# A change to a kernel

A Trainium2 kernel in raw Bass. Each change is traced through the code before it is run; then its result is given, and at the end why.

## The inputs

The reference program's inputs, by name, type and shape:

~~~text
x: float32 [32, 64, 256]
ctx_2048: float32 [32, 64, 256]
mask_BxS2_bf1: bool [32, 64]
L0_xattn_ln1_w: float32 [256]
L0_xattn_ln1_b: float32 [256]
L0_xattn_q_w: float32 [256, 256]
L0_xattn_q_b: float32 [256]
L0_xattn_k_w: float32 [256, 256]
L0_xattn_k_b: float32 [256]
L0_xattn_v_w: float32 [256, 256]
L0_xattn_v_b: float32 [256]
L0_xattn_cproj_w: float32 [256, 256]
L0_xattn_cproj_b: float32 [256]
L0_xattn_ln2_w: float32 [256]
L0_xattn_ln2_b: float32 [256]
L0_xattn_fc_w: float32 [256, 1024]
L0_xattn_fc_b: float32 [1024]
L0_xattn_proj_w: float32 [1024, 256]
L0_xattn_proj_b: float32 [256]
~~~

## The kernel

This version passes the check below. Parts that the changes do not touch are left out, as marked.

~~~python
from contextlib import ExitStack
import numpy as np
import concourse.bass as bass
from concourse import mybir
F32 = mybir.dt.float32
F32R = mybir.dt.float32r
BF16 = mybir.dt.bfloat16
U8 = mybir.dt.uint8
ALU = mybir.AluOpType
ACT = mybir.ActivationFunctionType
AX = mybir.AxisListType
P = 128
B, S, D, H = 32, 64, 256, 16
HD = D // H
INNER = 4 * D
N = B * S
KC = D // P
MB = INNER // P
GT = 256
TT = GT // P
G = N // GT
BG = GT // S
HP = H // 2
EPS = 1e-5
SCALE = 1.0 / float(np.sqrt(np.float32(HD)))
MASKED = -(2.0 ** 100)
PARTS = 3
Q_SLOTS = (0, 0, 0, 1, 1, 2)
K_SLOTS = (0, 1, 2, 0, 1, 0)
MASK_ROW = HD * len(Q_SLOTS)
LOADS_Q = len(Q_SLOTS)
LOADS_K = len(K_SLOTS) + 1
FC_CHUNKS = MB // 2
LOOPED = False
PAIR_OF_ONES = float(np.array([0x3F803F80], np.uint32).view(np.float32)[0])
COLS = {"ln1_w": 0, "ln1_b": 2, "q_b": 4, "k_b": 6, "v_b": 8, "ln2_w": 10, "ln2_b": 12, "fc_b": 14}
N_COLS = 14 + MB
def head_pos(h):
    return (h % 8) * 2 + h // 8
class Group:
    def __init__(self, j, c):
        self.j, self.c = j, c
        self.slot = c % 2
    def count(self, per_group, k=0):
        const = per_group * self.c + k
        if isinstance(self.j, int):
            return 2 * per_group * self.j + const
        return self.j * (2 * per_group) + const
    def loads(self, per_load, before=0):
        const = per_load * (self.c // 2 + 1 - before)
        if isinstance(self.j, int):
            return per_load * self.j + const
        return self.j * per_load + const
    def start(self):
        return self.count(GT)
def wait(eng, sem, value):
    if isinstance(value, int) and value <= 0:
        return
    eng.wait_ge(sem, value)
def build(nc, x, ctx_t, mask, cols, cproj_b, proj_b, q_w, k_w, v_w, cproj_w, fc_w, proj_w, out):
# ... lines 61 to 64 left out
    with ExitStack() as stack:
        def sb(name, shape, dt=F32):
            return stack.enter_context(nc.sbuf_tensor(name, shape, dt))
        def psum(name, shape, dt=F32):
            return stack.enter_context(nc.psum_tensor(name, shape, dt))
        def sem(name):
            return stack.enter_context(nc.semaphore(name))
        names = ("q", "k", "v", "c")
        w_raw = {n: sb(f"w_raw_{n}", [P, KC, D]) for n in names}
        w_hi = {n: sb(f"w_hi_{n}", [P, KC, D], F32R) for n in names}
        w_lo = {n: sb(f"w_lo_{n}", [P, KC, D], F32R) for n in names}
        fc_raw = sb("fc_raw", [P, KC, INNER])
        fc_hi = sb("fc_hi", [P, KC, INNER], F32R)
        fc_lo = sb("fc_lo", [P, KC, INNER], F32R)
        proj_raw = sb("proj_raw", [P, MB, D])
        proj_hi = sb("proj_hi", [P, MB, D], F32R)
        proj_lo = sb("proj_lo", [P, MB, D], F32R)
        col = sb("col", [P, N_COLS])
# ... lines 83 to 110 left out
        q_stack = [sb(f"q_stack{s}", [P, H, GT], BF16) for s in range(2)]
        k_stack = [sb(f"k_stack{s}", [P, H, GT], BF16) for s in range(2)]
        v_bd = [sb(f"v_bd{s}", [P, BG, HP, 2, HD]) for s in range(2)]
# ... lines 114 to 140 left out
        bank5 = psum("bank5", [P, 2, 256])
        bank6 = psum("bank6", [P, 2, 256])
        bank7 = psum("bank7", [P, 2, KC, P])
        n_t_ps = bank4[0:PARTS * H, 0, 0:P]
        fc_bank = [bank4, bank5, bank4, bank5]
        w_loaded = {n: sem(f"w_loaded_{n}") for n in ("q", "k", "v", "c", "fc", "proj")}
# ... lines 147 to 159 left out
        stacks_set = [sem(f"stacks_set{s}") for s in range(2)]
        v_zeroed = sem("v_zeroed")
        mask_ready = sem("mask_ready")
        vb_repeated = sem("vb_repeated")
        w_high = sem("w_high")
        w_split = sem("w_split")
        bias_summed = sem("bias_summed")
        bias_ready = sem("bias_ready")
# ... lines 168 to 182 left out
        q_second = sem("q_second")
# ... lines 184 to 202 left out
        var1_made = sem("var1_made")
        z_made = sem("z_made")
        k_left = sem("k_left")
        q_left = sem("q_left")
# ... lines 207 to 216 left out
        rs1_made = sem("rs1_made")
# ... lines 218 to 221 left out
        q_third = sem("q_third")
        o_split = sem("o_split")
        block = stack.enter_context(nc.Block())
        def set_stack(eng, s, stacks, word):
            eng.memset(stacks[s][MASK_ROW:P, :, :].rearrange("p h t -> p (h t)").bitcast(F32), word) \
               .then_inc(stacks_set[s], 1)
        def first_full(c):
            return c.c == 0 and isinstance(c.j, int)
        def mlp_out(t, last):
            return bank7[:, 0, :, :].rearrange("p k t -> p (k t)") if t and last else bank6[:, t, :]
        def run_steps(eng, first_step, step, first=3, last=G - 2):
            first_step(Group(0, 0))
            step(Group(0, 1), Group(0, 0), None)
            for i in range(1, first):
                step(Group(0, i + 1), Group(0, i), Group(0, i - 1))
            if LOOPED:
                with eng.Fori(0, (last - first + 1) // 2) as j:
                    for c in range(2):
                        step(Group(j, c + first + 1), Group(j, c + first), Group(j, c + first - 1))
            else:
                for i in range(first, last + 1):
                    step(Group(0, i + 1), Group(0, i), Group(0, i - 1))
            for i in range(last + 1, G + 1):
                step(Group(0, i + 1) if i + 1 < G else None, Group(0, i) if i < G else None, Group(0, i - 1))
        @block.sync
        def _(sp):
            def stack_up(g, name, slots, stacks, stacked, made):
                for k in range(PARTS):
                    sp.wait_ge(made[k], g.count(1, 1))
                    for n in range(len(slots)):
                        if slots[n] == k:
                            sp.dma_start(stacks[g.slot][HD * n:HD * (n + 1), :, :]
                                         .rearrange("r (h m) t -> r h (m t)", m=KC),
                                         part[name, k][:].rearrange("p m t -> p (m t)")) \
                              .then_inc(stacked[g.slot], 16)
            def stack_mask(g):
                sp.dma_start(k_stack[g.slot][MASK_ROW:MASK_ROW + 1, :, :],
                             mask_row[0:1, bass.ds(g.start(), GT)].unsqueeze(1).broadcast_to([1, H, GT])) \
                  .then_inc(k_stacked[g.slot], 16)
            def stack_k(g):
                stack_up(g, "k", K_SLOTS, k_stack, k_stacked, (k_lead, k_second, k_third))
            def stack_q(g):
                stack_up(g, "q", Q_SLOTS, q_stack, q_stacked, (q_lead, q_second, q_third))
            def first_step(a):
                stack_k(a)
                sp.wait_ge(stacks_set[0], 1)
                sp.wait_ge(mask_ready, 1)
                stack_mask(a)
                stack_q(a)
            def step(a, b, c, ahead=True):
                if a is not None:
                    if c is None:
                        sp.wait_ge(stacks_set[1], 2)
                    wait(sp, shifted, a.count(4, -4))
                    stack_mask(a)
                    stack_k(a)
                    stack_q(a)
                    if ahead:
                        load_x(Group(a.j, a.c + 1))
                        load_ctx(Group(a.j, a.c + 1))
                if c is not None and b is not None:
                    sp.wait_ge(y_made, c.count(1, 1))
                    sp.dma_start(out_rows[:, bass.ds(c.count(TT), TT), :], y[c.slot][:]).then_inc(stored[c.slot], 16)
                if b is None:
                    for t in range(TT):
                        sp.wait_ge(y_made, c.count(1, 1 + t))
                        sp.dma_start(out_rows[:, c.count(TT, t), :], y[c.slot][:, t, :]).then_inc(stored[c.slot], 16)
            def load_x(g):
                wait(sp, z_made, g.count(1, -1))
                wait(sp, xb_made, g.count(1, -1))
                sp.dma_start(x_in[g.slot][:], x_rows[:, bass.ds(g.count(TT), TT), :]).then_inc(x_loaded[g.slot], 16)
            def load_ctx(g):
                wait(sp, ctx_split, g.count(1, -1))
                sp.dma_start(ctx_in[g.slot][:],
                             ctx_v[:, :, bass.ds(g.start(), GT)]).then_inc(ctx_loaded[g.slot], 16)
            def load_w(name, dst, w):
                sp.dma_start(dst[:], w.rearrange("(k p) n -> p k n", p=P)).then_inc(w_loaded[name], 16)
# ... lines 299 to 327 left out
        def _(pool):
            gp = nc.gpsimd
            gp.memset(ident[:], 0.0).then_inc(idents_zeroed, 1)
            gp.memset(ident_b[:], 0.0).then_inc(idents_zeroed, 1)
            gp.memset(power[:], -0.5)
            pool.wait_ge(idents_zeroed, 2)
            for t in (ident, ident_b):
                gp.affine_select(out=t[:], in_=t[:], compare_op=ALU.not_equal, fill=1.0, base=0,
                                 pattern=[[-1, P]], channel_multiplier=1).then_inc(idents_ready, 1)
            def set_select():
                gp.memset(select[:], 0.0).then_inc(select_set, 1)
                for k in range(PARTS):
                    pool.wait_ge(select_set, 1 + k)
                    gp.affine_select(out=select[:], in_=select[:], compare_op=ALU.not_equal, fill=1.0, base=-H * k,
                                     pattern=[[-2, HP], [-1, 2], [0, S]], channel_multiplier=1) \
                      .then_inc(select_set, 1)
            def rest_of_ctx(a):
                pool.wait_ge(ctx_loaded[a.slot], a.loads(16))
                wait(pool, v_made, a.count(1))
                pool.wait_ge(ctx_high, a.count(1, 1))
                gp.tensor_tensor(ctx_lo[:], ctx_in[a.slot][:], ctx_hi[:].bitcast(F32),
                                 ALU.subtract).then_inc(ctx_split, 1)
            def scale_1(a):
                pool.wait_ge(var1_made, a.count(1, 1))
                wait(pool, z_made, a.count(1))
                gp.tensor_tensor(rs1[:], ve1[:], power[:], ALU.pow).then_inc(rs1_made, 1)
            def x_and_bias(a):
                pool.wait_ge(x_loaded[a.slot], a.loads(16))
                wait(pool, hid_made, a.count(2, -2))
                gp.tensor_tensor(xb[a.slot][:], x_in[a.slot][:],
                                 c_bias[:].unsqueeze(1).broadcast_to([P, TT, D]), ALU.add).then_inc(xb_made, 1)
            def first_step(a):
                pool.wait_ge(idents_ready, 2)
                scale_1(a)
                for s in range(2):
                    gp.memset(v_bd[s][:], 0.0).then_inc(v_zeroed, 1)
                third(a, "k", k_second, k_stacked, 16 * LOADS_K, k_third)
                pool.wait_ge(bias_ready, 2)
                x_and_bias(a)
                third(a, "q", q_second, q_stacked, 16 * LOADS_Q, q_third)
                set_select()
            def step(a, b, c):
                if a is not None:
                    rest_of_ctx(a)
                    scale_1(a)
                if c is not None and b is not None:
                    row_scale(c, 1)
                    keep_hidden(c, 1)
                if a is not None:
                    third(a, "k", k_second, k_stacked, 16 * LOADS_K, k_third)
                    x_and_bias(a)
                if b is not None:
                    rest_of_o(b, 0)
                if a is not None:
                    third(a, "q", q_second, q_stacked, 16 * LOADS_Q, q_third)
                if b is not None:
                    rest_of_o(b, 1)
                    row_scale(b, 0)
                    keep_hidden(b, 0)
                if b is not None and a is None:
                    row_scale(b, 1)
                    keep_hidden(b, 1)
            def third(g, n, second, stacked, per_load, made):
                pool.wait_ge(second, g.count(1, 1))
                before = Group(g.j, g.c - 1)
                if not (isinstance(g.j, int) and g.c == 0):
                    wait(pool, stacked[before.slot], before.loads(per_load))
                gp.tensor_tensor(part[n, 2][:], rest[n][:], part[n, 1][:], ALU.subtract).then_inc(made, 1)
            def row_scale(g, p):
                pool.wait_ge(var2_made, g.count(2, p + 1))
                gp.tensor_tensor(rs2[:, p:p + 1], ve2[:, p:p + 1], power[:, 0:1], ALU.pow).then_inc(rs2_made, 1)
            def keep_hidden(g, p):
                pool.wait_ge(hid_made, g.count(2, p + 1))
                if p == 0:
                    wait(pool, y_made, g.count(1, -1))
                gp.tensor_tensor(hb[g.slot][:, p, :], hid[:, p, :], pb_rows[:], ALU.add).then_inc(hb_made, 1)
            def rest_of_o(g, p):
                pool.wait_ge(o_high, g.count(2, p + 1))
                wait(pool, projected, g.count(2, p))
                gp.tensor_tensor(o_lo[:], o[:], o_hi[:].bitcast(F32), ALU.subtract).then_inc(o_split, 1)
            run_steps(pool, first_step, step)
        @block.scalar
        def _(act):
            sc = nc.scalar
            def fetch_table(func):
                sc.activation(table_scratch[:], power[0:1, 0:1], func)
            def lead(g, n, made, bank, bias, stacked, per_load, first):
                act.wait_ge(made, g.count(1, 1))
                before = Group(g.j, g.c - 1)
                if not (isinstance(g.j, int) and g.c == 0):
                    wait(act, stacked[before.slot], before.loads(per_load))
                for m in range(KC):
                    last = sc.activation(part[n, 0][:, m, :], bank[:, m, :], ACT.Identity, bias=bias[:, m:m + 1])
                last.then_inc(first, 1)
            def second(g, n, left, made):
                act.wait_ge(left, g.count(1, 1))
                sc.copy(part[n, 1][:], rest[n][:]).then_inc(made, 1)
            def keep_maxima(g, p):
                act.wait_ge(n_turned, g.count(2, p + 1))
                wait(act, shifted, g.count(4, 2 * p))
                sc.copy(n_t[:], n_t_ps).then_inc(n_kept, 1)
            def exp(g, p):
                wait(act, weighed, g.count(2, p - 1))
                for s in range(2):
                    act.wait_ge(shifted, g.count(4, 2 * p + s + 1))
                    sc.activation(probs[p][:, 4 * s:4 * s + 4, :, :],
                                  scores[:, s, :].rearrange("p (h b q) -> p h b q", h=4, b=2),
                                  ACT.Exp, scale=SCALE).then_inc(exped, 1)
            def o_lead(g, p):
                act.wait_ge(o_made, g.count(2, p + 1))
                wait(act, projected, g.count(2, p))
                sc.copy(o_hi[:], o[:]).then_inc(o_high, 1)
            def chunk(g, m):
                act.wait_ge(fc_made, g.count(4, m + 1))
                for h in range(2):
                    last = sc.activation(gelu[:, 2 * m + h, :], fc_bank[m][:, h, :], ACT.Gelu_apprx_tanh,
                                         bias=fc_bias[:, 2 * m + h:2 * m + h + 1])
                last.then_inc(gelued, 1)
            def high(dst, src, count):
                sc.copy(dst[:], src[:]).then_inc(count, 1)
            def high_of_ctx(a):
                act.wait_ge(ctx_loaded[a.slot], a.loads(16))
                wait(act, v_made, a.count(1))
                high(ctx_hi, ctx_in[a.slot], ctx_high)
            def keep_even_v(a, zeroed=False):
                act.wait_ge(v_made, a.count(1, 1))
                if zeroed:
                    act.wait_ge(v_zeroed, 2)
                wait(act, weighed, a.count(2, -2))
                for par in range(2):
                    last = sc.copy(
                        v_bd[a.slot][S * par:S * par + S, :, :, par, :]
                        .rearrange("p (t b) h d -> p t b h d", b=2)[:, :, 0, :, :],
                        bank6[0:S, :, :].rearrange("p t (h w d) -> p t h w d", w=2, d=HD)[:, :, :, par, :])
                last.then_inc(v_even_kept, 1)
            def high_of_z(a):
                act.wait_ge(z_turned, a.count(1, 1))
                wait(act, q_made, a.count(1))
                high(z_hi, bank1, z_high)
            def lead_k(a):
                lead(a, "k", k_made, bank0, col[:, COLS["k_b"]:COLS["k_b"] + KC], k_stacked, 16 * LOADS_K, k_lead)
            def lead_q(a):
                lead(a, "q", q_made, bank1, q_bias, q_stacked, 16 * LOADS_Q, q_lead)
            def first_step(a):
                act.wait_ge(w_loaded["k"], 16)
                high(w_hi["k"], w_raw["k"], w_high)
                high_of_ctx(a)
                act.wait_ge(w_loaded["q"], 16)
                act.wait_ge(col_loaded, 16)
                for k in range(KC):
                    w1 = col[:, COLS["ln1_w"] + k:COLS["ln1_w"] + k + 1]
                    last = sc.activation(w_hi["q"][:, k, :], w_raw["q"][:, k, :], ACT.Copy, scale=w1)
                last.then_inc(w_high, 1)
                act.wait_ge(w_loaded["v"], 16)
                high(w_hi["v"], w_raw["v"], w_high)
                lead_k(a)
                high_of_z(a)
                second(a, "k", k_left, k_second)
                act.wait_ge(bias_ready, 1)
                lead_q(a)
                second(a, "q", q_left, q_second)
                keep_even_v(a, zeroed=True)
                act.wait_ge(w_loaded["c"], 16)
                high(w_hi["c"], w_raw["c"], w_high)
                act.wait_ge(w_loaded["fc"], 16)
                for k in range(KC):
                    w2 = col[:, COLS["ln2_w"] + k:COLS["ln2_w"] + k + 1]
                    sc.activation(fc_hi[:, k, :], fc_raw[:, k, :], ACT.Copy, scale=w2).then_inc(w_high, 1)
                act.wait_ge(idents_ready, 2)
            def step(a, b, c):
                if a is not None:
                    high_of_ctx(a)
                if b is not None:
                    fetch_table(ACT.Exp)
                if a is not None:
                    lead_k(a)
                if b is not None:
                    keep_maxima(b, 0)
                if b is not None:
                    exp(b, 0)
                if a is not None:
                    high_of_z(a)
                    second(a, "k", k_left, k_second)
                if b is not None:
                    keep_maxima(b, 1)
                if c is not None:
                    act.wait_ge(z2_turned, c.count(1, 1))
                    wait(act, fc_made, c.count(4))
                    high(z2_hi, bank0, z2_high)
                if b is not None:
                    exp(b, 1)
                if c is not None:
                    fetch_table(ACT.Gelu_apprx_tanh)
                if a is not None:
                    keep_even_v(a, zeroed=c is None)
                    lead_q(a)
                    second(a, "q", q_left, q_second)
                if b is not None:
                    o_lead(b, 0)
                if c is not None:
                    if c.c == 0 and isinstance(c.j, int):
                        act.wait_ge(bias_ready, 3)
                    chunk(c, 0)
                    chunk(c, 1)
                    chunk(c, 2)
                if b is not None:
                    o_lead(b, 1)
                if c is not None:
                    chunk(c, 3)
                if b is not None and c is None:
                    act.wait_ge(w_loaded["proj"], 16)
                    high(proj_hi, proj_raw, w_high)
            run_steps(act, first_step, step)
        @block.vector
        def _(dve):
            ve = nc.vector
            def rest_of_w(name, count):
                dve.wait_ge(w_high, count)
                ve.tensor_tensor(w_lo[name][:], w_raw[name][:], w_hi[name][:].bitcast(F32),
                                 ALU.subtract).then_inc(w_split, 1)
            def carry_wait():
                ve.memset(wait_carrier[:], 0.0)
            def maxima(g, p):
                dve.wait_ge(scored, g.count(2, p + 1))
                ve.reduce_max(mx[:], scores[:, :, :].rearrange("p s (h k) -> p (s h) k", k=S),
                              AX.X).then_inc(maxed, 1)
                dve.wait_ge(maxed, g.count(2, p + 1))
                wait(dve, n_turned, g.count(2, p))
                ve.tensor_scalar(n_parts[:, 0, :], mx[:], -1.0, None, ALU.mult).then_inc(n_lead, 1)
                dve.wait_ge(n_lead, g.count(2, p + 1))
                ve.scalar_tensor_tensor(n_rest[:], mx[:], -1.0, n_parts[:, 0, :],
                                        ALU.mult, ALU.subtract).then_inc(n_left, 1)
                dve.wait_ge(n_left, g.count(2, p + 1))
                ve.tensor_copy(n_parts[:, 1, :], n_rest[:]).then_inc(n_second, 1)
                dve.wait_ge(n_second, g.count(2, p + 1))
                ve.tensor_tensor(n_parts[:, 2, :], n_rest[:], n_parts[:, 1, :], ALU.subtract).then_inc(n_split, 1)
            def hidden(g, p):
                bank = (bank1, bank5)[p]
# ... lines 566 to 576 left out
            def normal2(g, p):
                dve.wait_ge(rs2_made, g.count(2, p + 1))
                wait(dve, z2_turned, g.count(1))
                ve.tensor_scalar(z2[:, p, :], hid[:, p, :], mv2[:, p, 0:1], rs2[:, p:p + 1],
                                 ALU.subtract, ALU.mult).then_inc(z2_made, 1)
            def left(g, n, lead, bank, bias, second, rest_made):
                dve.wait_ge(lead, g.count(1, 1))
                wait(dve, second, g.count(1))
                for m in range(KC):
                    last = ve.scalar_tensor_tensor(rest[n][:, m, :], bank[:, m, :], bias[:, m:m + 1],
                                                   part[n, 0][:, m, :], ALU.add, ALU.subtract)
                last.then_inc(rest_made, 1)
            def outputs(g, p):
                dve.wait_ge(weighed, g.count(2, p + 1))
                ve.reciprocal(recip[:], bank7[:, 1, :, :]).then_inc(recip_made, 1)
                dve.wait_ge(recip_made, g.count(2, p + 1))
                wait(dve, o_split, g.count(2, p))
                ve.tensor_tensor(o[:], bank7[:, 0, :, :], recip[:], ALU.mult).then_inc(o_made, 1)
            def parts_of(g, m):
                dve.wait_ge(gelued, g.count(4, m + 1))
                wait(dve, mlp_made, g.count(1))
                ve.tensor_copy(g_hi[:, 2 * m:2 * m + 2, :], gelu[:, 2 * m:2 * m + 2, :]).then_inc(g_high, 1)
                dve.wait_ge(g_high, g.count(4, m + 1))
                ve.tensor_tensor(g_lo[:, 2 * m:2 * m + 2, :], gelu[:, 2 * m:2 * m + 2, :],
                                 g_hi[:, 2 * m:2 * m + 2, :].bitcast(F32), ALU.subtract).then_inc(g_split, 1)
            def stats1(a):
                dve.wait_ge(x_loaded[a.slot], a.loads(16))
                for t in range(TT):
                    last = ve.bn_stats(st1[:, t, :], x_in[a.slot][:, t, :])
                last.then_inc(st1_made, 1)
            def variance1(a):
                dve.wait_ge(st1_made, a.count(1, 1))
                carry_wait()
                for t in range(TT):
                    last = ve.bn_aggr(mv1[:, t, :], st1[:, t, :])
                last.then_inc(mv1_made, 1)
                dve.wait_ge(mv1_made, a.count(1, 1))
                ve.tensor_scalar(ve1[:], mv1[:, :, 1], EPS, None, ALU.add).then_inc(var1_made, 1)
            def normal1(a):
                dve.wait_ge(rs1_made, a.count(1, 1))
                wait(dve, z_turned, a.count(1))
                for t in range(TT):
                    last = ve.tensor_scalar(z[:, t, :], x_in[a.slot][:, t, :], mv1[:, t, 0:1], rs1[:, t:t + 1],
                                            ALU.subtract, ALU.mult)
                last.then_inc(z_made, 1)
            def left_k(a):
                left(a, "k", k_lead, bank0, col[:, COLS["k_b"]:COLS["k_b"] + KC], k_third, k_left)
            def left_q(a):
                left(a, "q", q_lead, bank1, q_bias, q_third, q_left)
            def keep_odd_v(a):
                dve.wait_ge(v_made, a.count(1, 1))
                wait(dve, weighed, a.count(2, -2))
                for par in range(2):
                    last = ve.tensor_copy(
                        v_bd[a.slot][S * par:S * par + S, :, :, par, :]
                        .rearrange("p (t b) h d -> p t b h d", b=2)[:, :, 1, :, :],
                        bank6[S:P, :, :].rearrange("p t (h w d) -> p t h w d", w=2, d=HD)[:, :, :, par, :])
                last.then_inc(v_odd_kept, 1)
            def rest_of_z(a):
                dve.wait_ge(z_high, a.count(1, 1))
                wait(dve, q_made, a.count(1))
                ve.tensor_tensor(z_lo[:], bank1[:], z_hi[:].bitcast(F32), ALU.subtract).then_inc(z_split, 1)
            def first_step(a):
                rest_of_w("k", 1)
                dve.wait_ge(ctx_high, 1)
                ve.tensor_tensor(ctx_lo[:], ctx_in[0][:], ctx_hi[:].bitcast(F32), ALU.subtract).then_inc(ctx_split, 1)
                stats1(a)
                variance1(a)
                dve.wait_ge(col_loaded, 16)
                ve.tensor_copy(vb_rep[:], col[:, COLS["v_b"]:COLS["v_b"] + KC].unsqueeze(2)
                               .broadcast_to([P, KC, P])).then_inc(vb_repeated, 1)
                ve.memset(ones_bd[:], 0.0).then_inc(ones_zeroed, 1)
                dve.wait_ge(ones_zeroed, 1)
                for w in range(2):
                    ve.memset(ones_bd[S * w:S * w + S, w, :], 1.0).then_inc(ones_ready, 1)
                normal1(a)
                dve.wait_ge(w_high, 2)
                for k in range(KC):
                    w1 = col[:, COLS["ln1_w"] + k:COLS["ln1_w"] + k + 1]
                    last = ve.scalar_tensor_tensor(w_lo["q"][:, k, :], w_raw["q"][:, k, :], w1,
                                                   w_hi["q"][:, k, :].bitcast(F32), ALU.mult, ALU.subtract)
                last.then_inc(w_split, 1)
                rest_of_w("v", 3)
                dve.wait_ge(mask_loaded, 16)
                ve.tensor_scalar(mask_row[:], mask_u8[:], 1.0, -MASKED, ALU.subtract,
                                 ALU.mult).then_inc(mask_ready, 1)
                left_k(a)
                rest_of_z(a)
                set_stack(ve, 0, k_stack, 0.0)
                dve.wait_ge(bias_summed, 1)
                ve.tensor_tensor(q_bias[:], bank7[:, 0, 0, 0:KC], col[:, COLS["q_b"]:COLS["q_b"] + KC],
                                 ALU.add).then_inc(bias_ready, 1)
                left_q(a)
                set_stack(ve, 0, q_stack, PAIR_OF_ONES)
                dve.wait_ge(bias_summed, 2)
                dve.wait_ge(rows_loaded, 32)
                ve.tensor_tensor(c_bias[:], bank5[:, 0, :], cb_rows[:], ALU.add).then_inc(bias_ready, 1)
                dve.wait_ge(v_zeroed, 2)
                keep_odd_v(a)
                set_stack(ve, 1, k_stack, 0.0)
                set_stack(ve, 1, q_stack, PAIR_OF_ONES)
                rest_of_w("c", 4)
            def step(a, b, c):
                if a is not None:
                    stats1(a)
                if c is None or first_full(c):
                    maxima(b, 0)
                if a is not None:
                    variance1(a)
# ... lines 686 to 690 left out
                    normal2(c, 1)
                if a is not None:
                    left_k(a)
                    rest_of_z(a)
                if b is not None:
                    maxima(b, 1)
                    outputs(b, 0)
                if c is not None:
                    dve.wait_ge(z2_high, c.count(1, 1))
                    wait(dve, fc_made, c.count(4))
                    ve.tensor_tensor(z2_lo[:], bank0[:], z2_hi[:].bitcast(F32), ALU.subtract).then_inc(z2_split, 1)
                if a is not None:
                    keep_odd_v(a)
                    left_q(a)
                if c is not None:
                    parts_of(c, 0)
                    parts_of(c, 1)
                if b is not None:
                    outputs(b, 1)
                if c is not None:
# ... lines 711 to 720 left out
                if c is not None and b is not None:
                    dve.wait_ge(mlp_made, c.count(1, 1))
                    dve.wait_ge(hb_made, c.count(2, 2))
                    wait(dve, stored[c.slot], c.loads(16, before=1))
                    ve.tensor_tensor(y[c.slot][:], bank6[:], hb[c.slot][:], ALU.add).then_inc(y_made, 1)
                if b is None:
                    dve.wait_ge(stored[c.slot], c.loads(16, before=1))
                    for t in range(TT):
                        dve.wait_ge(mlp_made, c.count(1, 1 + t))
                        dve.wait_ge(hb_made, c.count(2, 1 + t))
                        ve.tensor_tensor(y[c.slot][:, t, :], mlp_out(t, last=True), hb[c.slot][:, t, :],
                                         ALU.add).then_inc(y_made, 1)
                if c is None:
                    for k in range(KC):
                        w2 = col[:, COLS["ln2_w"] + k:COLS["ln2_w"] + k + 1]
                        dve.wait_ge(w_high, 5 + k)
                        ve.scalar_tensor_tensor(fc_lo[:, k, :], fc_raw[:, k, :], w2, fc_hi[:, k, :].bitcast(F32),
                                                ALU.mult, ALU.subtract).then_inc(w_split, 1)
                    dve.wait_ge(w_high, 7)
                    ve.tensor_tensor(proj_lo[:], proj_raw[:], proj_hi[:].bitcast(F32),
                                     ALU.subtract).then_inc(w_split, 1)
                    dve.wait_ge(bias_summed, 3)
                    ve.tensor_tensor(fc_bias[:], bank5[:, 1, 0:MB], col[:, COLS["fc_b"]:COLS["fc_b"] + MB],
                                     ALU.add).then_inc(bias_ready, 1)
            run_steps(dve, first_step, step)
        @block.tensor
        def _(pe):
            mm = nc.tensor.matmul
            def three_pass(out_ap, a_hi, a_lo, b_hi, b_lo, first, last):
                mm(out_ap, a_hi, b_hi, start=first, stop=False, skip_group_check=True)
                mm(out_ap, a_lo, b_hi, start=False, stop=False, skip_group_check=True)
                return mm(out_ap, a_hi, b_lo, start=False, stop=last, skip_group_check=True)
            def by_feature(bank, name, r_hi, r_lo):
                for m in range(KC):
                    cols_m = slice(P * m, P * m + P)
                    for k in range(KC):
                        last = three_pass(bank[:, m, :], w_hi[name][:, k, cols_m], w_lo[name][:, k, cols_m],
                                          r_hi[:, k, :], r_lo[:, k, :], m == 0 and k == 0, k == KC - 1)
                return last
            def turn(bank, src):
                for t in range(TT):
                    for k in range(KC):
                        last = nc.tensor.transpose(bank[:, k, P * t:P * t + P], src[:, t, P * k:P * k + P], ident[:])
                return last
# ... lines 765 to 774 left out
            def turn_maxima(g, p):
                pe.wait_ge(n_split, g.count(2, p + 1))
                mm(n_t_ps, n_parts[:].rearrange("p k h -> p (k h)"), ident_b[:], start=True, stop=True,
                   skip_group_check=True).then_inc(n_turned, 1)
            def shift(g, p):
                q, k = q_stack[g.slot], k_stack[g.slot]
                pe.wait_ge(n_kept, g.count(2, p + 1))
                for s in range(2):
                    for i in range(4):
                        mm(scores[:, s, P * i:P * i + P], select[:, 4 * s + i, :, :].rearrange("r w k -> r (w k)"),
                           n_t[:], start=(i == 0), stop=False, skip_group_check=True)
                    for i in range(4):
                        for b in range(2):
                            rows = slice(S * (2 * p + b), S * (2 * p + b) + S)
                            for par in range(2):
                                pos = head_pos(2 * (4 * s + i) + par)
                                last = mm(scores[S * par:S * par + S, s, P * i + S * b:P * i + S * b + S],
                                          k[:, pos, rows], q[:, pos, rows], start=False, stop=True,
                                          skip_group_check=True)
                    last.then_inc(shifted, 1)
            def weigh(g, p):
                pe.wait_ge(exped, g.count(4, 2 * p + 2))
                wait(pe, o_made, g.count(2, p))
                for half in range(KC):
                    for b in range(2):
                        cols_b = slice(S * b, S * b + S)
                        for kind in range(2):
                            for i in range(4):
                                hp = 4 * half + i
                                w = ones_bd[:] if kind else v_bd[g.slot][:, 2 * p + b, hp, :, :]
                                last = mm(bank7[32 * i:32 * i + 32, kind, half, cols_b],
                                          w.rearrange("p w d -> p (w d)"), probs[p][:, hp, b, :],
                                          start=True, stop=True, skip_group_check=True)
                last.then_inc(weighed, 1)
            def project(g, p, g_next):
                pe.wait_ge(o_split, g.count(2, p + 1))
                if p == 0:
                    if g_next is not None:
                        pe.wait_ge(q_left, g_next.count(1, 1))
                    bank = bank1
                else:
                    bank = bank5
                for k in range(KC):
                    last = three_pass(bank[:, 0, :], o_hi[:, k, :], o_lo[:, k, :], w_hi["c"][:, k, :],
                                      w_lo["c"][:, k, :], k == 0, k == KC - 1)
                last.then_inc(projected, 1)
            def fc_chunk(g, m):
                bank = fc_bank[m]
                for h in range(2):
                    cols_m = slice(P * (2 * m + h), P * (2 * m + h) + P)
                    for k in range(KC):
                        last = three_pass(bank[:, h, :], fc_hi[:, k, cols_m], fc_lo[:, k, cols_m],
                                          z2_hi[:, k, :], z2_lo[:, k, :], h == 0 and k == 0, k == KC - 1)
                last.then_inc(fc_made, 1)
            def make_k(a):
                pe.wait_ge(ctx_split, a.count(1, 1))
                wait(pe, z2_split, a.count(1, -2))
                by_feature(bank0, "k", ctx_hi, ctx_lo).then_inc(k_made, 1)
            def make_v(a, t):
                if t == 0:
                    wait(pe, y_made, a.count(1, -2))
                rows = slice(P * t, P * t + P)
                for k in range(KC):
                    last = three_pass(bank6[:, t, :], ctx_hi[:, k, rows], ctx_lo[:, k, rows],
                                      w_hi["v"][:, k, :], w_lo["v"][:, k, :], t == 0 and k == 0, k == KC - 1)
                if t == TT - 1:
                    last.then_inc(v_made, 1)
            def turn_z(a):
                pe.wait_ge(z_made, a.count(1, 1))
                wait(pe, hid_made, a.count(2, -3))
                turn(bank1, z).then_inc(z_turned, 1)
            def make_q(a):
                pe.wait_ge(z_split, a.count(1, 1))
                by_feature(bank1, "q", z_hi, z_lo).then_inc(q_made, 1)
            def column_sums(out_cols, w_name_raw, vec, blocks):
                for m in range(blocks):
                    for k in range(KC):
                        last = mm(out_cols[:, m:m + 1], w_name_raw[:, k, P * m:P * m + P],
                                  col[:, COLS[vec] + k:COLS[vec] + k + 1],
                                  start=(m == 0 and k == 0), stop=(k == KC - 1), skip_group_check=True)
                last.then_inc(bias_summed, 1)
            def first_step(a):
                pe.wait_ge(w_split, 1)
                make_k(a)
                pe.wait_ge(idents_ready, 2)
                turn_z(a)
                pe.wait_ge(col_loaded, 16)
                pe.wait_ge(w_loaded["q"], 16)
                column_sums(bank7[:, 0, 0, 0:KC], w_raw["q"], "ln1_b", KC)
                pe.wait_ge(w_split, 2)
                make_q(a)
                pe.wait_ge(w_split, 3)
                make_v(a, 0)
                make_v(a, 1)
                pe.wait_ge(w_loaded["c"], 16)
                pe.wait_ge(vb_repeated, 1)
                for k in range(KC):
                    last = mm(bank5[:, 0, :], vb_rep[:, k, :], w_raw["c"][:, k, :], start=(k == 0),
                              stop=(k == KC - 1), skip_group_check=True)
                last.then_inc(bias_summed, 1)
            def first_score(g):
                pe.wait_ge(k_stacked[g.slot], g.loads(16 * LOADS_K))
                pe.wait_ge(q_stacked[g.slot], g.loads(16 * LOADS_Q))
                score(g, 0)
            def mlp(g, m, t, last_group=False):
                rows = slice(P * t, P * t + P)
                for k in (2 * m, 2 * m + 1):
                    last = three_pass(mlp_out(t, last_group), g_hi[:, k, rows], g_lo[:, k, rows],
                                      proj_hi[:, k, :], proj_lo[:, k, :],
                                      k == 0 and (t == 0 or last_group), k == MB - 1)
                return last
            def step(a, b, c):
# ... lines 887 to 890 left out
                if c is not None and b is not None:
                    if first_full(c):
                        pe.wait_ge(bias_ready, 3)
                    project(c, 1, a)
                if a is not None:
                    make_k(a)
                if early:
                    if c is None:
                        pe.wait_ge(stacks_set[0], 2)
                    first_score(b)
                if a is not None:
# ... lines 902 to 914 left out
                    score(b, 1)
                    if c is None:
                        pe.wait_ge(v_even_kept, 1)
                        pe.wait_ge(v_odd_kept, 1)
                        pe.wait_ge(ones_ready, 2)
                    weigh(b, 0)
                if a is not None and not early:
                    make_v(a, 1)
                if b is not None:
                    turn_maxima(b, 1)
                if c is not None:
                    pe.wait_ge(z2_made, c.count(2, 2))
                    if a is not None:
                        pe.wait_ge(k_left, a.count(1, 1))
                    turn(bank0, z2).then_inc(z2_turned, 1)
                if b is not None:
                    shift(b, 1)
                if a is not None:
                    make_q(a)
                if c is not None:
                    pe.wait_ge(z2_split, c.count(1, 1))
                    if first_full(c):
                        pe.wait_ge(w_split, 7)
                    fc_chunk(c, 0)
                    pe.wait_ge(hid_made, c.count(2, 2))
# ... lines 940 to 945 left out
                        fc_chunk(c, m)
                if b is not None:
                    if c is None:
                        pe.wait_ge(w_split, 4)
                    project(b, 0, a)
                if c is None:
                    pe.wait_ge(w_loaded["fc"], 16)
                    pe.wait_ge(bias_ready, 2)
                    column_sums(bank5[:, 1, 0:MB], fc_raw, "ln2_b", MB)
                elif b is not None:
                    if a is not None:
                        pe.wait_ge(v_even_kept, a.count(1, 1))
                        pe.wait_ge(v_odd_kept, a.count(1, 1))
                    else:
                        pe.wait_ge(y_made, c.count(1))
# ... lines 961 to 979 left out
_INS = ("x", "ctx_t", "mask", "cols", "cproj_b", "proj_b", "q_w", "k_w", "v_w", "cproj_w", "fc_w", "proj_w")
def kernel(**inputs):
    import concourse.bacc as bacc
    from concourse.bass_utils import run_bass_kernel_spmd
    def by_partition(name):
        return np.asarray(inputs["L0_xattn_" + name]).reshape(-1, P).T
    def head_minor(w):
        halves = w.reshape(*w.shape[:-1], KC, P // HD, HD)
        return np.swapaxes(halves, -1, -2).reshape(w.shape)
# ... lines 989 to 1001 left out
    args = [nc.dram_tensor(f"in_{n}", a.shape, mybir.dt.from_np(a.dtype), kind="ExternalInput").ap()
            for n, a in arrays.items()]
    out = nc.dram_tensor("out", (N, D), F32, kind="ExternalOutput").ap()
# ... lines 1005 to 1008 left out
~~~

## The check

Each version is built for the chip and then run in the instruction-level simulator with its race detector on. The run must end, and the outputs must be finite and agree with the reference within bounds. A version can fail by a data race, a semaphore race, a deadlock, NaN or inf, wrong values, a read of memory that it has not written, or a refusal by the build. The simulator fills memory that was never written with NaN and refuses most reads of bytes that still belong to an earlier tile.

## Change 1, to the kernel above

~~~diff
--- before.py
+++ after.py
@@ -356,37 +356,47 @@
                 wait(pool, hid_made, a.count(2, -2))
                 gp.tensor_tensor(xb[a.slot][:], x_in[a.slot][:],
                                  c_bias[:].unsqueeze(1).broadcast_to([P, TT, D]), ALU.add).then_inc(xb_made, 1)
+            def set_stacks(s, before):
+                pool.wait_ge(before, 1)
+                set_stack(gp, s, k_stack, 0.0)
+                set_stack(gp, s, q_stack, PAIR_OF_ONES)
+                pool.wait_ge(stacks_set[s], 2)
             def first_step(a):
+                set_select()
                 pool.wait_ge(idents_ready, 2)
                 scale_1(a)
-                for s in range(2):
-                    gp.memset(v_bd[s][:], 0.0).then_inc(v_zeroed, 1)
+                set_stacks(0, rs1_made)
+                gp.memset(v_bd[0][:], 0.0).then_inc(v_zeroed, 1)
                 third(a, "k", k_second, k_stacked, 16 * LOADS_K, k_third)
-                pool.wait_ge(bias_ready, 2)
-                x_and_bias(a)
+                gp.memset(v_bd[1][:], 0.0).then_inc(v_zeroed, 1)
                 third(a, "q", q_second, q_stacked, 16 * LOADS_Q, q_third)
-                set_select()
+                set_stacks(1, q_third)
             def step(a, b, c):
                 if a is not None:
                     rest_of_ctx(a)
                     scale_1(a)
-                if c is not None and b is not None:
-                    row_scale(c, 1)
+                if c is None:
+                    pool.wait_ge(bias_ready, 2)
+                    x_and_bias(b)
+                if c is not None:
+                    if b is not None:
+                        row_scale(c, 1)
+                    keep_hidden(c, 0)
                     keep_hidden(c, 1)
                 if a is not None:
                     third(a, "k", k_second, k_stacked, 16 * LOADS_K, k_third)
                     x_and_bias(a)
-                if b is not None:
+                if b is not None and c is not None:
                     rest_of_o(b, 0)
                 if a is not None:
                     third(a, "q", q_second, q_stacked, 16 * LOADS_Q, q_third)
                 if b is not None:
+                    if c is None:
+                        rest_of_o(b, 0)
                     rest_of_o(b, 1)
                     row_scale(b, 0)
-                    keep_hidden(b, 0)
                 if b is not None and a is None:
                     row_scale(b, 1)
-                    keep_hidden(b, 1)
             def third(g, n, second, stacked, per_load, made):
                 pool.wait_ge(second, g.count(1, 1))
                 before = Group(g.j, g.c - 1)
@@ -480,8 +490,8 @@
                 last.then_inc(w_high, 1)
                 act.wait_ge(w_loaded["v"], 16)
                 high(w_hi["v"], w_raw["v"], w_high)
+                high_of_z(a)
                 lead_k(a)
-                high_of_z(a)
                 second(a, "k", k_left, k_second)
                 act.wait_ge(bias_ready, 1)
                 lead_q(a)
@@ -499,17 +509,25 @@
                     high_of_ctx(a)
                 if b is not None:
                     fetch_table(ACT.Exp)
-                if a is not None:
+                if c is None:
+                    act.wait_ge(w_loaded["proj"], 16)
+                    high(proj_hi, proj_raw, w_high)
                     lead_k(a)
                 if b is not None:
                     keep_maxima(b, 0)
+                if a is not None and c is not None:
+                    lead_k(a)
                 if b is not None:
                     exp(b, 0)
                 if a is not None:
                     high_of_z(a)
                     second(a, "k", k_left, k_second)
+                if c is None:
+                    lead_q(a)
                 if b is not None:
                     keep_maxima(b, 1)
+                if c is None:
+                    second(a, "q", q_left, q_second)
                 if c is not None:
                     act.wait_ge(z2_turned, c.count(1, 1))
                     wait(act, fc_made, c.count(4))
@@ -520,23 +538,23 @@
                     fetch_table(ACT.Gelu_apprx_tanh)
                 if a is not None:
                     keep_even_v(a, zeroed=c is None)
+                if a is not None and c is not None:
                     lead_q(a)
-                    second(a, "q", q_left, q_second)
-                if b is not None:
-                    o_lead(b, 0)
-                if c is not None:
-                    if c.c == 0 and isinstance(c.j, int):
+                if c is not None:
+                    if first_full(c):
                         act.wait_ge(bias_ready, 3)
                     chunk(c, 0)
+                if a is not None and c is not None:
+                    second(a, "q", q_left, q_second)
+                if b is not None:
+                    o_lead(b, 0)
+                if c is not None:
                     chunk(c, 1)
                     chunk(c, 2)
                 if b is not None:
                     o_lead(b, 1)
                 if c is not None:
                     chunk(c, 3)
-                if b is not None and c is None:
-                    act.wait_ge(w_loaded["proj"], 16)
-                    high(proj_hi, proj_raw, w_high)
             run_steps(act, first_step, step)
         @block.vector
         def _(dve):
@@ -656,26 +674,27 @@
                     last = ve.scalar_tensor_tensor(w_lo["q"][:, k, :], w_raw["q"][:, k, :], w1,
                                                    w_hi["q"][:, k, :].bitcast(F32), ALU.mult, ALU.subtract)
                 last.then_inc(w_split, 1)
-                rest_of_w("v", 3)
                 dve.wait_ge(mask_loaded, 16)
                 ve.tensor_scalar(mask_row[:], mask_u8[:], 1.0, -MASKED, ALU.subtract,
                                  ALU.mult).then_inc(mask_ready, 1)
+                rest_of_z(a)
                 left_k(a)
-                rest_of_z(a)
-                set_stack(ve, 0, k_stack, 0.0)
+                rest_of_w("v", 3)
                 dve.wait_ge(bias_summed, 1)
                 ve.tensor_tensor(q_bias[:], bank7[:, 0, 0, 0:KC], col[:, COLS["q_b"]:COLS["q_b"] + KC],
                                  ALU.add).then_inc(bias_ready, 1)
                 left_q(a)
-                set_stack(ve, 0, q_stack, PAIR_OF_ONES)
+                dve.wait_ge(v_zeroed, 2)
+                keep_odd_v(a)
                 dve.wait_ge(bias_summed, 2)
                 dve.wait_ge(rows_loaded, 32)
                 ve.tensor_tensor(c_bias[:], bank5[:, 0, :], cb_rows[:], ALU.add).then_inc(bias_ready, 1)
-                dve.wait_ge(v_zeroed, 2)
-                keep_odd_v(a)
-                set_stack(ve, 1, k_stack, 0.0)
-                set_stack(ve, 1, q_stack, PAIR_OF_ONES)
                 rest_of_w("c", 4)
+                for k in range(KC):
+                    w2 = col[:, COLS["ln2_w"] + k:COLS["ln2_w"] + k + 1]
+                    dve.wait_ge(w_high, 5 + k)
+                    ve.scalar_tensor_tensor(fc_lo[:, k, :], fc_raw[:, k, :], w2, fc_hi[:, k, :].bitcast(F32),
+                                            ALU.mult, ALU.subtract).then_inc(w_split, 1)
             def step(a, b, c):
                 if a is not None:
                     stats1(a)
@@ -694,6 +713,9 @@
                     rest_of_z(a)
                 if b is not None:
                     maxima(b, 1)
+                if c is None:
+                    left_q(a)
+                if b is not None:
                     outputs(b, 0)
                 if c is not None:
                     dve.wait_ge(z2_high, c.count(1, 1))
@@ -701,6 +723,11 @@
                     ve.tensor_tensor(z2_lo[:], bank0[:], z2_hi[:].bitcast(F32), ALU.subtract).then_inc(z2_split, 1)
                 if a is not None:
                     keep_odd_v(a)
+                if c is None:
+                    dve.wait_ge(w_high, 7)
+                    ve.tensor_tensor(proj_lo[:], proj_raw[:], proj_hi[:].bitcast(F32),
+                                     ALU.subtract).then_inc(w_split, 1)
+                elif a is not None:
                     left_q(a)
                 if c is not None:
                     parts_of(c, 0)
@@ -731,14 +758,6 @@
                         ve.tensor_tensor(y[c.slot][:, t, :], mlp_out(t, last=True), hb[c.slot][:, t, :],
                                          ALU.add).then_inc(y_made, 1)
                 if c is None:
-                    for k in range(KC):
-                        w2 = col[:, COLS["ln2_w"] + k:COLS["ln2_w"] + k + 1]
-                        dve.wait_ge(w_high, 5 + k)
-                        ve.scalar_tensor_tensor(fc_lo[:, k, :], fc_raw[:, k, :], w2, fc_hi[:, k, :].bitcast(F32),
-                                                ALU.mult, ALU.subtract).then_inc(w_split, 1)
-                    dve.wait_ge(w_high, 7)
-                    ve.tensor_tensor(proj_lo[:], proj_raw[:], proj_hi[:].bitcast(F32),
-                                     ALU.subtract).then_inc(w_split, 1)
                     dve.wait_ge(bias_summed, 3)
                     ve.tensor_tensor(fc_bias[:], bank5[:, 1, 0:MB], col[:, COLS["fc_b"]:COLS["fc_b"] + MB],
                                      ALU.add).then_inc(bias_ready, 1)
@@ -847,12 +866,12 @@
                 pe.wait_ge(z_split, a.count(1, 1))
                 by_feature(bank1, "q", z_hi, z_lo).then_inc(q_made, 1)
             def column_sums(out_cols, w_name_raw, vec, blocks):
-                for m in range(blocks):
+                for m in blocks:
                     for k in range(KC):
                         last = mm(out_cols[:, m:m + 1], w_name_raw[:, k, P * m:P * m + P],
                                   col[:, COLS[vec] + k:COLS[vec] + k + 1],
                                   start=(m == 0 and k == 0), stop=(k == KC - 1), skip_group_check=True)
-                last.then_inc(bias_summed, 1)
+                return last
             def first_step(a):
                 pe.wait_ge(w_split, 1)
                 make_k(a)
@@ -860,7 +879,7 @@
                 turn_z(a)
                 pe.wait_ge(col_loaded, 16)
                 pe.wait_ge(w_loaded["q"], 16)
-                column_sums(bank7[:, 0, 0, 0:KC], w_raw["q"], "ln1_b", KC)
+                column_sums(bank7[:, 0, 0, 0:KC], w_raw["q"], "ln1_b", range(KC)).then_inc(bias_summed, 1)
                 pe.wait_ge(w_split, 2)
                 make_q(a)
                 pe.wait_ge(w_split, 3)
@@ -872,6 +891,9 @@
                     last = mm(bank5[:, 0, :], vb_rep[:, k, :], w_raw["c"][:, k, :], start=(k == 0),
                               stop=(k == KC - 1), skip_group_check=True)
                 last.then_inc(bias_summed, 1)
+                pe.wait_ge(w_loaded["fc"], 16)
+                pe.wait_ge(bias_ready, 2)
+                column_sums(bank5[:, 1, 0:MB], fc_raw, "ln2_b", range(MB // 2))
             def first_score(g):
                 pe.wait_ge(k_stacked[g.slot], g.loads(16 * LOADS_K))
                 pe.wait_ge(q_stacked[g.slot], g.loads(16 * LOADS_Q))
@@ -918,6 +940,8 @@
                         pe.wait_ge(v_odd_kept, 1)
                         pe.wait_ge(ones_ready, 2)
                     weigh(b, 0)
+                if c is None:
+                    make_q(a)
                 if a is not None and not early:
                     make_v(a, 1)
                 if b is not None:
@@ -929,7 +953,7 @@
                     turn(bank0, z2).then_inc(z2_turned, 1)
                 if b is not None:
                     shift(b, 1)
-                if a is not None:
+                if a is not None and c is not None:
                     make_q(a)
                 if c is not None:
                     pe.wait_ge(z2_split, c.count(1, 1))
@@ -949,9 +973,7 @@
                         pe.wait_ge(w_split, 4)
                     project(b, 0, a)
                 if c is None:
-                    pe.wait_ge(w_loaded["fc"], 16)
-                    pe.wait_ge(bias_ready, 2)
-                    column_sums(bank5[:, 1, 0:MB], fc_raw, "ln2_b", MB)
+                    column_sums(bank5[:, 1, 0:MB], fc_raw, "ln2_b", range(MB // 2, MB)).then_inc(bias_summed, 1)
                 elif b is not None:
                     if a is not None:
                         pe.wait_ge(v_even_kept, a.count(1, 1))
~~~

### Trace

1. Hunks in order.
- Pool: new `set_stacks` moves the four stack memsets from DVE to Pool (`stacks_set`, `rs1_made`, `q_third`). `set_select()` moves to the top. The `v_bd` memsets are split. `x_and_bias` of group 0 moves into the first step. `keep_hidden(g, 0)` moves one step later (`hid`, `hb`, `hb_made`). `rest_of_o(b, 0)` is reordered for `c is None`.
- ACT first_step: `high_of_z` before `lead_k`.
- ACT step: `proj_hi` copy at the top of the first step (`w_high` 7); `lead_k`, `lead_q`, `second`, `chunk(c, 0)`, `o_lead` reordered.
- DVE first_step: reorder, `set_stack` removed, `fc_lo` moved in (`w_split` 5, 6).
- DVE step: `left_q` early and `proj_lo` for `c is None`.
- PE: `column_sums` takes a range. Columns 0 to 3 of `bank5[:, 1, 0:MB]` are summed in first_step, 4 to 7 at the end of the first step. `make_q(a)` comes early for `c is None`.

2. The mask DMA of slot 0. MASK_ROW = 16 × 6 = 96. SP runs `sp.wait_ge(stacks_set[0], 1)`, then `stack_mask(a)` writes row 96 of `k_stack[0]`. Pool issues the k memset and then the q memset, both with `.then_inc(stacks_set[s], 1)`, with no wait between them. In the passing code `left_q`, with its waits, stood between the two on DVE. Can count 1 come from the q memset? The Trainium skill, "GPSIMD Engine Reference", states that each core starts the next instruction once its own share is done, and that an instruction completes when all eight cores are done. Both memsets cover partitions 96 to 127, so the same cores run k before q. The k memset's completion therefore likely comes first. A wait for 1 on a semaphore with two back-to-back increments from one engine remains a possible semaphore race. Slot 1 uses `stacks_set[1], 2` and PE uses `stacks_set[0], 2`, both full counts.

3. `set_select` at the top. The memset increments `select_set`, and each `affine_select` waits for `1 + k`. It follows the ident selects, which touch other tensors. PE reads `select` in `shift(0, 0)`. The read lies behind `rs1_made`, then `z_made` and the score chain, all later than in Pool's queue. `scale_1` reads `power`, with several waits now between its memset and the read.

4. `w_high` and `w_split` counts. ACT increments: k 1, q 2, v 3, c 4, fc 5 and 6, proj 7. DVE increments `w_split`: k 1, q 2, v 3, c 4, fc 5 and 6, proj 7. The order matches PE's waits for 3, 4 and 7. `rest_of_w("v", 3)` now follows `left_k`, which needs `k_lead` 1. ACT gives it after `high_of_z`, which needs only `z_turned` 1. No cycle forms.

5. First-step cycle check. PE waits `bias_ready` 2 at the end of first_step. DVE gives it after `left_q` (needs `q_lead` 1, from `q_made` 1 and `bias_ready` 1), `v_zeroed` 2 and `bias_summed` 2. Pool's second `v_bd` memset follows `third(k)`, which needs `k_second` 1, from `k_left` 1. All are reachable without `bias_ready` 2.

6. Early `make_q(1)` with a = 1, b = 0. It waits `z_split` 2 and overwrites bank1. ACT's read `high_of_z(1)` precedes `rest_of_z`, which waits `z_high` 2. `lead_q(1)` waits `q_made` 2 and `q_stacked[0]` at 96. PE reaches `make_q` after `weigh(0, 0)`, which needs `exped` 2, and ACT runs `exp(0, 0)` before `lead_q`. DVE's `left_q(1)` waits `q_lead` 2 and `q_third` 1, after `maxima(0, 1)`, whose `score(b, 1)` precedes `weigh`. `turn_maxima(0, 1)` then needs only `n_split` 2. `project(0, 0, a)` keeps `pe.wait_ge(q_left, 2)` for bank1.

7. Pool in the first step. Order: `x_and_bias(0)` after `bias_ready` 2, `third(1, k)`, `x_and_bias(1)`, `third(1, q)`, `rest_of_o(0, 0)`. `xb_made` still counts group 0 then 1. `third(1, q)` needs `q_second` 2, which ACT gives after `keep_maxima(0, 1)` and before `o_lead(0, 0)`, so the orders agree. The reader of `xb[0]` is in `hidden`, whose lines are left out.

8. The split column sums. Columns 0 to 3 open with `start=True` at m = 0, k = 0, after `bias_ready` 2 has closed the read of `bank5[:, 0, :]`. bank5 is [128, 2, 256] fp32, 2 KiB, one bank. The Trainium skill, "PSUM — Partial Sum Buffer", states that the first flag clears the written-bits of the whole bank and a flagless matmul overwrites where bits are clear. Columns 4 to 7 at k = 0 find clear bits and overwrite; k = 1 adds. This holds if no matmul touches bank5 in between. For `c is None`, `project(b, 0)` uses bank1, and `project(c, 1)` and `fc_chunk` are guarded by `c`. The tensor `scores` is declared in lines left out. The DVE read waits `bias_summed` 3, incremented on the last matmul.

9. `keep_hidden(c, 0)` one step later. It reads `hid[:, 0, :]` of group c after `hid_made` ≥ 2c + 1. The next write of those bytes is `hidden(c + 1, 0)` on DVE, in the same step, where c + 1 is b. Any wait on `hb_made` inside `hidden` is left out, so the printed chain is tested. `hidden(b, 0)` reads bank1 after `project(b, 0)`, which waits `o_split` 2b + 1, given by `rest_of_o(b, 0)`. In Pool's new order that follows both `keep_hidden(c, ·)` calls, with waits and, for a present, `third` between. For c = 0: `keep_hidden(0, 0)`, `keep_hidden(0, 1)`, `third(2, k)`, `x_and_bias(2)`, `rest_of_o(1, 0)`. Both are full-width Pool operations, each core finishing the earlier first. Increments of `hb_made` keep their sequence: 1, 2 for group 0, 15, 16 for group 7. The `y` writer waits `hb_made` 2c + 2 late in the same step.

10. Does the later position deadlock? `keep_hidden(c, 0)` waits `y_made` c − 1, met steps earlier, and sits beside `keep_hidden(c, 1)`, whose `hid_made` wait is larger. In the last step (c = 7, b None) both run, and DVE waits `hb_made` 15 and 16. `row_scale(7, 1)` stays in the step before. `hid_made` 16 must have been given there, as the removed `keep_hidden(b, 1)` required.

11. ACT steady order: `chunk(c, 0)` now precedes `second(a, q)` and `o_lead(b, 0)`. It needs `fc_made` 4c + 1. PE's `fc_chunk(c, 0)` needs `z2_split`, given by DVE before `left_q`, and comes before `project(b, 0)`. `keep_maxima(b, 0)` before `lead_k(a)`: `n_turned` depends on `maxima(b, 0)`, which DVE runs ahead of `left_k`. For c = 0, `chunk` waits `bias_ready` 3, given at the end of DVE's first step.

12. Forecast. No printed line gives a certain fault. The possible ones, ranked: the count-1 wait of step 2, then the `hid` read of step 9. The riskiest new access is the mask DMA into `k_stack[0]` row 96, closed by `sp.wait_ge(stacks_set[0], 1)` given per-core order on Pool. A pass is expected.

Verdict before the run: it passes the check (chance of passing: 62 in 100).

### Result

The version passed the check.

## Why change 1 passed

A near version failed with a data race:

~~~text
RaceCondition: Serialization hazard (Pool instruction with Q7 core 6 writing SBUF partitions 96-111 then Pool instruction with Q7 core 0 writing SBUF partitions 96-111): the earlier instruction is Pool instruction #15 and engine Pool is only synchronized with Pool instructions through #13 when the current instruction issues; two Q7 cores both reading, or both writing, the same 16 SBUF partitions at the same time can corrupt data and hang the Pool engine (seen on trn2 hardware). Make the Pool engine wait for the earlier instruction's completion before it issues the current one.
Earlier instruction:
[cut]
~~~

From that version to this one:

~~~diff
--- before.py
+++ after.py
@@ -357,5 +357,6 @@
                 gp.tensor_tensor(xb[a.slot][:], x_in[a.slot][:],
                                  c_bias[:].unsqueeze(1).broadcast_to([P, TT, D]), ALU.add).then_inc(xb_made, 1)
-            def set_stacks(s):
+            def set_stacks(s, before):
+                pool.wait_ge(before, 1)
                 set_stack(gp, s, k_stack, 0.0)
                 set_stack(gp, s, q_stack, PAIR_OF_ONES)
@@ -365,10 +366,10 @@
                 pool.wait_ge(idents_ready, 2)
                 scale_1(a)
-                set_stacks(0)
+                set_stacks(0, rs1_made)
                 gp.memset(v_bd[0][:], 0.0).then_inc(v_zeroed, 1)
                 third(a, "k", k_second, k_stacked, 16 * LOADS_K, k_third)
                 gp.memset(v_bd[1][:], 0.0).then_inc(v_zeroed, 1)
                 third(a, "q", q_second, q_stacked, 16 * LOADS_Q, q_third)
-                set_stacks(1)
+                set_stacks(1, q_third)
             def step(a, b, c):
                 if a is not None:
~~~

The weakest place was the move of the four `set_stack` memsets onto Pool. They cover `MASK_ROW:P`, partitions 96 to 127. They follow full-width Pool writes: `scale_1` into `rs1`, and `third(a, "q", ...)` into `part["q", 2]`.

The rule comes from the message. Two Pool instructions in which different Q7 cores both write, or both read, the same 16 partitions need a completion wait between them, which it states by partition and not by tensor. It names core 6 on partitions 96-111, then core 0 on the same. That is likely `scale_1`, then the k memset, whose 32 partitions start on core 0.

`pool.wait_ge(before, 1)`, with `rs1_made` and `q_third`, closes this. The near version lacks only that wait. The trailing `pool.wait_ge(stacks_set[s], 2)` likely guards the reverse order into the `v_bd[0]` memset (removal not run). In the kernel before the change these memsets ran on DVE, so no such pair arose.

The Trainium skill, "GPSIMD Engine Reference", agrees that consecutive Pool instructions are no barrier between cores. The message reports corruption and hangs on trn2; the simulator pass settles nothing about the chip.

The trace in hindsight. The pass was forecast without the real risk: the semaphores of `pool.wait_ge(before, 1)`, `rs1_made` and `q_third`, are listed in step 1, and what that wait guards is never asked. No step asked which Q7 cores write the Pool neighbours of the memsets. Step 12 ranked the mask DMA riskiest instead.

Step 9's "Both are full-width Pool operations, each core finishing the earlier first" holds here, since both span 128 partitions. Step 2's same-cores argument also holds, since both memsets share one range.

Steps 8 and 9 rested on left-out lines (`scores`, `hidden`), and step 3 on an indirect chain. The run raised no semaphore race on `stacks_set[0], 1` and no race on `hid` or `select`, in the simulator only.

To carry over. When an instruction on a partition range that does not start at 0 is moved onto Pool, check every Pool instruction before and after it that no completion wait or explicit drain separates from it, not just the nearest ones. Where different Q7 cores would both write, or both read, the same 16 partitions, a completion wait or an explicit drain is needed between the two, even when the tensors differ.
